# A change to a kernel

A Trainium2 kernel in Tile for eight cores. Each change is traced through the code before it is run; then its result is given, and at the end why.

## The inputs

From the reference program:

~~~python
kernel_name = 'mk_sandwich_d1_jaxref_r8_9ef7e9'
~~~

The reference program's inputs, by name, type and shape, before any split over the cores:

~~~text
L0_attn_x: bfloat16 [16, 512, 128]
L0_attn_w_qkv: bfloat16 [384, 128]
L0_attn_b_qkv: bfloat16 [384]
L0_attn_w_g1: bfloat16 [8, 128]
L0_attn_b_g1: bfloat16 [8]
L0_attn_w_g2: bfloat16 [128, 8]
L0_attn_b_g2: bfloat16 [128]
L0_attn_w_out: bfloat16 [128, 128]
L0_attn_b_out: bfloat16 [128]
L0_attn_ln_g: bfloat16 [128]
L0_attn_ln_b: bfloat16 [128]
L0_ffn_router_w: bfloat16 [8, 128]
L0_ffn_rg: bfloat16 [8, 128, 512]
L0_ffn_ru: bfloat16 [8, 128, 512]
L0_ffn_rd: bfloat16 [8, 512, 128]
L0_ffn_sg: bfloat16 [128, 1024]
L0_ffn_su: bfloat16 [128, 1024]
L0_ffn_sd: bfloat16 [1024, 128]
~~~

## The kernel

This version passes the check below.

~~~python
import math
import numpy as np
import concourse.bass as bass
from concourse import mybir
F32 = mybir.dt.float32
BF = mybir.dt.bfloat16
FH = mybir.dt.float16
ALU = mybir.AluOpType
ACT = mybir.ActivationFunctionType
AX = mybir.AxisListType
ENG = mybir.EngineType
RG = [list(range(8))]
CAP = 1280
SET_LN = "natural_log_exp_and_others"
SET_EXP = "exp_and_others"
SET_SILU = "silu_and_others"
POOL_STEPS = (1, 3, 20, 23, 26)
def input_shard_spec():
    return {"L0_attn_x": (("core_a", "core_b", "hbm"), None, None)}
def _pack(parts):
    off, cols, n = {}, [], 0
    for k, v in parts.items():
        off[k] = (n, v.shape[1])
        n += v.shape[1]
        cols.append(v)
    return np.concatenate(cols, 1).astype(np.float16), off
def _consts():
    q = np.arange(128)
    early = {"ident": np.eye(128)}
    sel = np.zeros((128, 3, 128))
    sel[0, 0] = 1
    sel[2, 1] = 1
    sel[3, 2] = 1
    early["sel"] = sel.reshape(128, 384)
    early["ltm"] = np.tile(np.r_[np.ones(8), np.zeros(8)], (128, 1))
    late = {"hmask": ((q[:, None] // 8) == (q[None, :] // 8)) * 1.0}
    late["L"] = (q[:, None] < q[None, :]) * 1.0
    late["iota"] = np.tile(np.repeat(np.arange(64) + 1, 8), (128, 1))
    return _pack(early), _pack(late)
def kernel(tc, ins, outs):
    nc = tc.nc
    early, late = _consts()
    with (
        tc.sbuf_pool(name="sb", bufs=1) as sb,
        tc.sbuf_pool(name="wk", bufs=4) as wk,
        tc.psum_pool(name="ps", bufs=2) as pp,
        nc.allow_low_precision(reason="small integer counts are exact in fp16"),
    ):
        def ps(tag, shape, dt=F32):
            return pp.tile(shape, dt, tag="ps" + tag, name="ps" + tag)
        def st(shape, dt, name):
            return sb.tile(shape, dt, name=name)
        with tc.manual_schedule(engines={ENG.Activation}):
            env = _attention(tc, ins, st, wk, ps, early, late)
        with tc.manual_schedule(engines={ENG.Activation, ENG.PE}):
            _ffn(tc, ins, outs[0], st, wk, ps, env)
class Env:
    pass
def _attention(tc, ins, st, wk, ps, early, late):
    nc = tc.nc
    V, S, P, T = nc.vector, nc.scalar, nc.gpsimd, nc.tensor
    (earr, eoff), (larr, loff) = early, late
    e_dram = nc.inline_tensor(earr, name="c_early")
    l_dram = nc.inline_tensor(larr, name="c_late")
    pid = V.partition_id()
    env = Env()
    xsrc = ins["L0_attn_x"].rearrange("j (p u g) f -> u (j p) (g f)", p=64, u=2)
    xs = [st([128, 4, 128], BF, f"xs{h}") for h in range(2)]
    for h, eng in enumerate((nc.sync, nc.scalar)):
        eng.dma_start(out=xs[h][:].rearrange("p g f -> p (g f)"), in_=xsrc[h])
    ce = st([128, earr.shape[1]], FH, "ce")
    nc.sync.dma_start(out=ce[:], in_=e_dram[:])
    def load(name, shape, src, eng=nc.sync, dt=BF):
        t = st(shape, dt, name)
        eng.dma_start(out=t[:], in_=src)
        return t
    warm = st([128, 128], FH, "warm")
    P.memset(warm[:], 0.0)
    wqkv = load("wqkv", [128, 3, 128], ins["L0_attn_w_qkv"][:, :].rearrange("(t o) h -> o t h", t=3), nc.scalar)
    brow = st([7, 128], BF, "brow")
    P.dma_start(out=brow[0:3, :], in_=ins["L0_attn_b_qkv"][:].rearrange("(t o) -> t o", t=3))
    for n, k in enumerate(["b_out", "b_g2", "ln_g", "ln_b"]):
        P.dma_start(out=brow[3 + n:4 + n, :], in_=ins["L0_attn_" + k][:].unsqueeze(0))
    wg2 = load("wg2", [128, 8], ins["L0_attn_w_g2"][:, :])
    wg1 = load("wg1", [8, 128], ins["L0_attn_w_g1"][:, :])
    bg1 = load("bg1", [8, 1], ins["L0_attn_b_g1"][:].unsqueeze(1))
    wout = load("wout", [128, 128], ins["L0_attn_w_out"][:, :])
    rw = load("rw", [8, 128], ins["L0_ffn_router_w"][:, :])
    cl = load("cl", [128, larr.shape[1]], l_dram[:], dt=FH)
    env.sg = load("sg", [128, 1024], ins["L0_ffn_sg"][:, :])
    env.su = load("su", [128, 1024], ins["L0_ffn_su"][:, :])
    env.sd = load("sd", [128, 8, 128], ins["L0_ffn_sd"][:, :].rearrange("(p c) f -> p c f", c=8))
    env.rg = load("rg", [128, 8, 512], ins["L0_ffn_rg"][:, :, :].rearrange("e h i -> h e i"))
    env.ru = load("ru", [128, 8, 512], ins["L0_ffn_ru"][:, :, :].rearrange("e h i -> h e i"))
    env.rd = load("rd", [128, 8, 4, 128], ins["L0_ffn_rd"][:, :, :].rearrange("e (p c) f -> p e c f", c=4))
    def C(k):
        if k in eoff:
            o, n = eoff[k]
            return ce[:, o:o + n]
        o, n = loff[k]
        return cl[:, o:o + n]
    env.C = C
    ident = C("ident")
    selc = C("sel").rearrange("p (t q) -> p t q", t=3)
    def cst(val, name, shape=(128, 1), dt=F32):
        t = st(list(shape), dt, name)
        P.memset(t[:], val)
        return t
    epsc = cst(1e-5, "epsc")
    eps2 = cst(float(np.finfo(np.float32).eps), "eps2")
    lnk = cst(-math.log(128.0), "lnk")
    onesb = cst(1.0, "onesb", (128, 2), BF)
    env.epsc, env.eps2 = epsc, eps2
    S.preload_act_table_set(SET_LN)
    def stats(src, name):
        s6 = st([128, 4, 6], F32, name + "_st")
        mv = st([128, 4, 2], F32, name + "_mv")
        for g in range(4):
            V.bn_stats(s6[:, g, :], src(g))
        for g in range(4):
            V.bn_aggr(mv[:, g, :], s6[:, g, :])
        return mv
    def rstd(dst, src, bias, scale=1.0, ebias=None):
        kw = {} if ebias is None else {"bias": ebias}
        S.activation(dst, src, ACT.Ln, bias=bias, scale=scale)
        S.activation(dst, dst, ACT.Exp, scale=-0.5, **kw)
    env.stats, env.rstd = stats, rstd
    mv1, rs1 = [], []
    for h in range(2):
        mv1.append(stats(lambda g: xs[h][:, g, :], f"l1{h}"))
        r = st([128, 4], F32, f"rs1{h}")
        rstd(r[:], mv1[h][:, :, 1], epsc[:])
        rs1.append(r)
    S.preload_act_table_set(SET_EXP)
    identb = st([128, 128], BF, "identb")
    V.tensor_copy(identb[:], ident)
    wT_ps = ps("M", [128, 3, 128], BF)
    for t in (1, 0, 2):
        T.transpose(wT_ps[:, t, :], wqkv[:, t, :], identb[:])
    wT = st([128, 3, 128], BF, "wT")
    V.tensor_copy(wT[:], wT_ps[:])
    xnT = []
    for h in range(2):
        xn = st([128, 4, 128], FH, f"xn{h}")
        tp = ps("G", [128, 4, 128], FH)
        for g in range(4):
            V.tensor_scalar(xn[:, g, :], xs[h][:, g, :], mv1[h][:, g, 0:1], rs1[h][:, g:g + 1], ALU.subtract, ALU.mult)
            T.transpose(tp[:, g, :], xn[:, g, :], ident)
        xt = st([128, 4, 128], FH, f"xnT{h}")
        if h == 0:
            S.copy(xt[:], tp[:])
        else:
            V.tensor_copy(xt[:], tp[:])
        xnT.append(xt)
    mx = st([128, 2, 2], F32, "mx")
    for h in range(2):
        kp = ps("U", [128, 4, 128])
        T.matmul(kp[:], wT[:, 1, :], xnT[h][:], start=True, stop=True)
        V.tensor_reduce(mx[:, :, h], kp[:].rearrange("c g (j t) -> c j g t", j=2), AX.XY, ALU.max)
    nm = st([128, 2], FH, "nm")
    V.tensor_reduce(nm[:], mx[:], AX.X, ALU.max, negate=True)
    nmb = st([128, 2, 64], FH, "nmb")
    V.tensor_copy(nmb[:], nm[:].unsqueeze(2).to_broadcast([128, 2, 64]))
    sm_ps = ps("M", [128, 256], BF)
    T.transpose(sm_ps[0:8, 0:128], wg2[:], identb[:])
    T.transpose(sm_ps[:, 128:136], rw[:], identb[0:8, 0:8])
    T.transpose(sm_ps[:, 136:143], brow[:], identb[0:7, 0:7])
    wg2T = st([8, 128], BF, "wg2T")
    V.tensor_copy(wg2T[:], sm_ps[0:8, 0:128])
    env.rwT = st([128, 8], BF, "rwT")
    V.tensor_copy(env.rwT[:], sm_ps[:, 128:136])
    bcol = st([128, 7], F32, "bcol")
    V.tensor_copy(bcol[:], sm_ps[:, 136:143])
    wg_ps = ps("M", [128, 136])
    T.matmul(wg_ps[:, 0:128], wg1[:], wg2T[:], start=True, stop=True)
    T.matmul(wg_ps[:, 128:129], wg2T[:], bg1[:], start=True, stop=True)
    wgT = st([128, 128], FH, "wgT")
    V.tensor_copy(wgT[:], wg_ps[:, 0:128])
    gbh = st([128, 1], F32, "gbh")
    V.tensor_tensor(gbh[:], wg_ps[:, 128:129], bcol[:, 4:5], ALU.add)
    V.tensor_scalar(gbh[:], gbh[:], 0.5, None, ALU.mult)
    kbs = []
    for h in range(2):
        kb = ps("L", [128, 4, 128])
        for g in range(4):
            T.matmul(kb[:, g, :], xnT[h][:, g, :], wT[:, 1, :], start=(g == 0), stop=False, skip_group_check=True)
        kbs.append(kb)
    th1 = []
    for h in range(2):
        gp = ps("G", [128, 4, 128])
        T.matmul(gp[:], wgT[:], xnT[h][:], start=True, stop=True)
        th = wk.tile([128, 4, 128], FH, name="th")
        S.activation(th[:], gp[:], ACT.Tanh, bias=gbh[:], scale=0.5)
        t1 = st([128, 4, 128], FH, f"th1{h}")
        V.tensor_scalar(t1[:], th[:], 1.0, None, ALU.add)
        th1.append(t1)
    ek = []
    for h in range(2):
        T.matmul(kbs[h][:], nmb[:].rearrange("c j t -> c (j t)"), ident.unsqueeze(1).to_broadcast([128, 4, 128]), start=False, stop=True, skip_group_check=True)
        e = st([128, 4, 128], FH, f"ek{h}")
        S.activation(e[:], kbs[h][:], ACT.Exp)
        ek.append(e)
    v1 = []
    for h in range(2):
        v = st([128, 4, 132], FH, f"v1{h}")
        P.memset(v[:, :, 128:132], 1.0 / 32)
        vp = ps("U", [128, 4, 128])
        for g in range(4):
            T.matmul(vp[:, g, :], xnT[h][:, g, :], wT[:, 2, :], start=True, stop=True)
        V.tensor_copy(v[:, :, 0:128], vp[:])
        v1.append(v)
    qs = []
    for h in range(2):
        qp = ps("G", [128, 4, 128])
        T.matmul(qp[:], brow[:], selc[0:7, 0:1, :].to_broadcast([7, 4, 128]), start=True, stop=False)
        T.matmul(qp[:], wT[:, 0, :], xnT[h][:], start=False, stop=True)
        tq = wk.tile([128, 4, 128], FH, name="tq")
        S.activation(tq[:], qp[:], ACT.Tanh, scale=0.5)
        q = st([128, 4, 128], FH, f"qs{h}")
        V.scalar_tensor_tensor(q[:], tq[:], 1.0, qp[:], ALU.add, ALU.mult)
        qs.append(q)
    S.preload_act_table_set(SET_LN)
    hmask = C("hmask")
    bv_ps = ps("M", [128, 128])
    T.matmul(bv_ps[:], selc[0:7, 1, :], brow[:], start=True, stop=True)
    bvm = st([128, 128], F32, "bvm")
    V.tensor_tensor(bvm[:], bv_ps[:], hmask, ALU.mult)
    bvr = st([128, 1], F32, "bvr")
    V.tensor_reduce(bvr[:], bvm[:], AX.X, ALU.add)
    V.tensor_scalar(bvr[:], bvr[:], 1.0 / 128, None, ALU.mult)
    V.tensor_scalar(bvm[:], bvm[:], bvr[:], 32.0, ALU.subtract, ALU.mult)
    kvc = st([128, 2, 128], FH, "kvc")
    km = st([128, 2, 128], F32, "km")
    kr = st([128, 2], F32, "kr")
    rc = st([128, 2], F32, "rc")
    kv = [ps("U", [128, 132]) for _ in range(2)]
    for g in range(8):
        for j in range(2):
            sl = slice(64 * j, 64 * j + 64)
            T.matmul(kv[j][:, 0:130], ek[g // 4][sl, g % 4, :], v1[g // 4][sl, g % 4, 0:130], start=(g == 0), stop=(g == 7))
    for j in range(2):
        V.reciprocal(rc[:, j:j + 1], kv[j][:, 128:129])
        V.scalar_tensor_tensor(km[:, j, :], kv[j][:, 0:128], rc[:, j:j + 1], hmask, ALU.mult, ALU.mult)
    V.tensor_reduce(kr[:], km[:], AX.X, ALU.add)
    V.tensor_scalar(kr[:], kr[:], 1.0 / 128, None, ALU.mult)
    for j in range(2):
        V.scalar_tensor_tensor(kvc[:, j, :], km[:, j, :], kr[:, j:j + 1], bvm[:], ALU.subtract, ALU.add)
    wo_ps = ps("M", [128, 128], BF)
    T.transpose(wo_ps[:], wout[:], identb[:])
    wo_m = st([128, 1], F32, "wo_m")
    V.tensor_reduce(wo_m[:], wo_ps[:], AX.X, ALU.add)
    V.tensor_scalar(wo_m[:], wo_m[:], 1.0 / 128, None, ALU.mult)
    woc = st([128, 128], F32, "woc")
    V.tensor_scalar(woc[:], wo_ps[:], wo_m[:], None, ALU.subtract)
    W1 = st([128, 128], FH, "W1")
    P.tensor_scalar(W1[:], woc[:], bcol[:, 5:6], None, ALU.mult)
    W2 = st([128, 128], FH, "W2")
    P.tensor_scalar(W2[:], woc[:], bcol[:, 6:7], 0.5, ALU.mult, ALU.mult)
    bm = st([7, 1], F32, "bm")
    V.tensor_reduce(bm[:], brow[:], AX.X, ALU.add)
    V.tensor_scalar(bm[:], bm[:], 1.0 / 128, None, ALU.mult)
    browc = st([7, 128], FH, "browc")
    V.tensor_scalar(browc[:], brow[:], bm[:], None, ALU.subtract)
    Bp = []
    for h in range(2):
        b = ps("L", [128, 4, 128])
        T.matmul(b[:], selc[0:7, 2, :], browc[:].unsqueeze(1).to_broadcast([7, 4, 128]), start=True, stop=False, skip_group_check=True)
        for g in range(4):
            T.matmul(b[:, g, :], th1[h][:, g, :], W2[:], start=False, stop=(g == 3), skip_group_check=True)
        bs = st([128, 4, 128], F32, f"Bs{h}")
        S.copy(bs[:], b[:])
        Bp.append(bs)
    ops, sqs = [], []
    for h in range(2):
        op = ps("G", [128, 4, 128])
        for j in range(2):
            T.matmul(op[:, :, 64 * j:64 * j + 64], kvc[:, j, :], qs[h][:, :, 64 * j:64 * j + 64], start=(j == 0), stop=(j == 1), skip_group_check=True)
        sq = wk.tile([128, 4, 128], BF, name="sq")
        S.activation(sq[:], op[:], ACT.Square)
        ops.append(op)
        sqs.append(sq)
    x1, aa, sss = [], [], []
    for h in range(2):
        vps = ps("M", [128, 4])
        for g in range(4):
            T.matmul(vps[:, g:g + 1], sqs[h][:, g, :], onesb[:, 0:1], start=True, stop=True)
        r0 = st([128, 4], F32, f"r0{h}")
        rstd(r0[:], vps[:], epsc[:], 1.0 / (128 * 4096), lnk[:])
        u = wk.tile([128, 4, 128], FH, name="u")
        V.tensor_tensor(u[:], ops[h][:], th1[h][:], ALU.mult)
        Ap = ps("U", [128, 4, 128])
        for g in range(4):
            T.matmul(Ap[:, g, :], u[:, g, :], W1[:], start=True, stop=True)
        a = st([128, 4, 128], F32, f"a{h}")
        for g in range(4):
            V.scalar_tensor_tensor(a[:, g, :], Ap[:, g, :], r0[:, g:g + 1], Bp[h][:, g, :], ALU.mult, ALU.add)
        aa.append(a)
    for h in range(2):
        ss = st([128, 4], F32, f"ss{h}")
        for g in range(4):
            dump = wk.tile([128, 128], BF, name="dump")
            S.activation(dump[:], aa[h][:, g, :], ACT.Square, accum_out=ss[:, g:g + 1])
        r1 = st([128, 4], F32, f"r1{h}")
        rstd(r1[:], ss[:], epsc[:], 1.0 / 128)
        x = st([128, 4, 128], F32, f"x1{h}")
        for g in range(4):
            V.scalar_tensor_tensor(x[:, g, :], aa[h][:, g, :], r1[:, g:g + 1], xs[h][:, g, :], ALU.mult, ALU.add)
        x1.append(x)
    env.x1 = x1
    lt = st([128, 8], F32, "lt")
    o = eoff["ltm"][0]
    V.tensor_copy(lt[:], ce[:, bass.ds(o + 8 - pid, 8)])
    env.AB = st([128, 8, 128], FH, "AB")
    for d in range(8):
        P.tensor_scalar(env.AB[:, d, :], ident, lt[:, d:d + 1], None, ALU.mult)
    P.tensor_tensor(env.AB[:], env.AB[:], C("L").unsqueeze(1).to_broadcast([128, 8, 128]), ALU.add)
    wps = ps("M", [128, 128])
    for _ in range(60):
        T.matmul(wps[:], warm[:], warm[:], start=True, stop=True)
    return env
def _ffn(tc, ins, out, st, wk, ps, env):
    nc = tc.nc
    V, S, P, T = nc.vector, nc.scalar, nc.gpsimd, nc.tensor
    C, stats, rstd = env.C, env.stats, env.rstd
    ident = C("ident")
    xr = [st([128, 4, 128], F32, f"xr{h}") for h in range(2)]
    with tc.collective(replica_groups=RG, shared_outs=[xr[0][:], xr[1][:]], sems=2) as cc:
        inc = [0, 0]
        for h in range(2):
            inc[h] += cc.remote_dma_broadcast_einops(
                xr[h][:].rearrange("p g f -> p (g f)"), env.x1[h][:].rearrange("p g f -> p (g f)"),
                remote_sem=cc.sems[h], rearrange="R (j i S) f -> S (R j i) f", sizes={"j": 2, "i": 8})
        for h in range(2):
            cc.wait_inc(cc.sems[h], inc[h], acquire=[xr[h][:]])
    rs2 = st([128, 8], F32, "rs2")
    rr = st([128, 8], F32, "rr")
    nb2 = st([128, 8], F32, "nb2")
    mv2, h2, hT = [], [], []
    for h in range(2):
        mv2.append(stats(lambda g: xr[h][:, g, :], f"l2{h}"))
        rstd(rs2[:, 4 * h:4 * h + 4], mv2[h][:, :, 1], env.epsc[:])
    for h in range(2):
        r = rs2[:, 4 * h:4 * h + 4]
        V.scalar_tensor_tensor(nb2[:, 4 * h:4 * h + 4], mv2[h][:, :, 0], -1.0, r, ALU.mult, ALU.mult)
        t = st([128, 4, 128], FH, f"h2{h}")
        tp = ps("M", [128, 4, 128], FH)
        for g in range(4):
            gg = 4 * h + g
            if g < 3:
                V.tensor_scalar(t[:, g, :], xr[h][:, g, :], mv2[h][:, g, 0:1], rs2[:, gg:gg + 1], ALU.subtract, ALU.mult)
            else:
                S.activation(t[:, g, :], xr[h][:, g, :], ACT.Identity, bias=nb2[:, gg:gg + 1], scale=rs2[:, gg:gg + 1])
            T.transpose(tp[:, g, :], t[:, g, :], ident)
        h2.append(t)
        t = st([128, 4, 128], FH, f"hT{h}")
        if h == 0:
            S.copy(t[:], tp[:])
        else:
            V.tensor_copy(t[:], tp[:])
        hT.append(t)
        P.tensor_tensor(rr[:, 4 * h:4 * h + 4], r, r, ALU.mult)
        P.tensor_tensor(rr[:, 4 * h:4 * h + 4], rr[:, 4 * h:4 * h + 4], mv2[h][:, :, 1], ALU.mult)
    rstd(rr[:], rr[:], env.eps2[:])
    S.preload_act_table_set(SET_SILU)
    lp = ps("M", [128, 8, 8])
    for g in range(8):
        T.matmul(lp[:, g, :], hT[g // 4][:, g % 4, :], env.rwT[:], start=True, stop=True)
    sgv = env.sg[:].rearrange("h (m c) -> h c m", c=8)
    suv = env.su[:].rearrange("h (m c) -> h c m", c=8)
    rgv = env.rg[:].rearrange("h e (m c) -> h e c m", c=4)
    ruv = env.ru[:].rearrange("h e (m c) -> h e c m", c=4)
    hs = [st([128, 8, 512], BF, f"hs{h}") for h in range(2)]
    xg = [st([128, 8, 2, 64], FH, f"xg{h}") for h in range(2)]
    hrs, gus = {}, {}
    def gate_up(n):
        if n >= 32:
            return
        gp, up = ps("G", [128, 512]), ps("U", [128, 512])
        gus[n] = gp, up
        h, c = (n % 16) // 8, n % 8
        if n < 16:
            mv = hT[h][:].rearrange("f g q -> f (g q)")
            T.matmul(gp[:], sgv[:, c, :], mv, start=True, stop=True)
            T.matmul(up[:], suv[:, c, :], mv, start=True, stop=True)
        else:
            mv = xg[h][:, c].rearrange("f a s -> f (a s)")
            for o, w in ((gp, rgv), (up, ruv)):
                for k in range(4):
                    T.matmul(o[:, 128 * k:128 * k + 128], w[:, c, k, :], mv, start=True, stop=True)
    def glu(n):
        h, c = (n % 16) // 8, n % 8
        if n < 16:
            dst = hs[h][:, c, :]
        else:
            hrs[n] = wk.tile([128, 4, 128], BF, name="hr")
            dst = hrs[n][:].rearrange("i c s -> i (c s)")
        gp, up = gus.pop(n)
        si = wk.tile([128, 512], BF, name="si")
        S.activation(si[:], gp[:], ACT.Silu)
        if n in POOL_STEPS:
            ub = wk.tile([128, 512], BF, name="ub")
            S.copy(ub[:], up[:])
            P.tensor_tensor(dst, si[:], ub[:], ALU.mult)
        else:
            V.tensor_tensor(dst, si[:], up[:], ALU.mult)
    gate_up(0)
    gate_up(1)
    lg = st([128, 8, 8], F32, "lg")
    V.tensor_copy(lg[:], lp[:])
    m1 = st([128, 8], F32, "m1")
    m2 = st([128, 8], F32, "m2")
    e1 = st([128, 8, 8], F32, "e1")
    l2 = st([128, 8, 8], F32, "l2")
    bc = lambda t: t.unsqueeze(2).to_broadcast([128, 8, 8])
    V.tensor_reduce(m1[:], lg[:], AX.X, ALU.max)
    V.tensor_tensor(e1[:], lg[:], bc(m1[:]), ALU.is_equal)
    V.scalar_tensor_tensor(l2[:], e1[:], -1e30, lg[:], ALU.mult, ALU.add)
    V.tensor_reduce(m2[:], l2[:], AX.X, ALU.max)
    sel = st([128, 4, 2, 8], FH, "sel")
    self_ = sel[:].rearrange("q a t e -> q (a t) e")
    V.tensor_tensor(self_, lg[:], bc(m2[:]), ALU.is_ge)
    rsum = st([128, 8], FH, "rsum")
    V.tensor_reduce(rsum[:], self_.rearrange("q g e -> q e g"), AX.X, ALU.add)
    rall = st([128, 8, 8], FH, "rall")
    with tc.collective(replica_groups=RG, shared_outs=[rall[:]], sems=1) as cc:
        (recv,) = cc.sems
        n = cc.remote_dma_broadcast_einops(rall[:], rsum[:], remote_sem=recv, repeat="R p e -> S p R e")
        cc.wait_inc(recv, n, acquire=[rall[:]])
    dd = st([128, 8], F32, "dd")
    thw = st([128, 8], F32, "thw")
    w2 = st([128, 8], F32, "w2")
    wd = st([128, 8, 8], FH, "wd")
    wa = st([128, 8, 8], F32, "wa")
    pps = ps("M", [128, 4, 2, 8])
    posS = st([128, 8, 8], F32, "posS")
    rk = ps("M", [128, 8, 8])
    posm = st([128, 8, 8], FH, "posm")
    oh = [st([128, 64, 8], FH, f"oh{g}") for g in range(8)]
    ohw = [st([128, 64, 8], FH, f"ohw{g}") for g in range(8)]
    ohts = [st([128, 2, 8, 128], FH, f"oht{h}") for h in range(2)]
    eos = [st([128, 8, 128], BF, f"eo{h}") for h in range(2)]
    racc = st([128, 8, 128], FH, "racc")
    P.memset(racc[:], 0.0)
    fps = [ps("L", [128, 2, 2, 128]) for _ in range(2)]
    eps_ = {}
    def combine_weights():
        P.tensor_tensor(dd[:], m1[:], m2[:], ALU.subtract)
        P.tensor_tensor(dd[:], dd[:], rr[:], ALU.mult)
        S.activation(thw[:], dd[:], ACT.Tanh, scale=0.5)
        P.tensor_scalar(w2[:], thw[:], -0.5, 0.5, ALU.mult, ALU.add)
        P.tensor_tensor(wa[:], self_, bc(w2[:]), ALU.mult)
        P.tensor_tensor(e1[:], e1[:], bc(thw[:]), ALU.mult)
        P.tensor_tensor(wd[:], wa[:], e1[:], ALU.add)
    def slots():
        L = C("L")
        T.matmul(pps[:], L, sel[:, :, 0:1, :].to_broadcast([128, 4, 2, 8]), start=True, stop=False, skip_group_check=True)
        T.matmul(pps[:], L, sel[:, :, 1:2, :].to_broadcast([128, 4, 2, 8]), start=False, stop=False, skip_group_check=True)
        T.matmul(pps[:, :, 1, :], ident, sel[:, :, 0, :], start=False, stop=True, skip_group_check=True)
        V.scalar_tensor_tensor(posS[:], pps[:].rearrange("q a t e -> q (a t) e"), 1.0, self_, ALU.add, ALU.mult)
        for g in range(7):
            T.matmul(rk[:, g + 1:8, :], ident, self_[:, g:g + 1, :].to_broadcast([128, 7 - g, 8]), start=(g == 0), stop=False, skip_group_check=True)
    def ranks():
        for d in range(8):
            T.matmul(rk[:], env.AB[:, d, :], rall[:, d:d + 1, :].to_broadcast([128, 8, 8]), start=False, stop=(d == 7), skip_group_check=True)
        V.scalar_tensor_tensor(posm[:], rk[:], float(CAP), posS[:], ALU.is_lt, ALU.mult)
    def onehot(gs):
        for g in gs:
            V.tensor_tensor(oh[g][:], C("iota").rearrange("q (s e) -> q s e", e=8), posm[:, g:g + 1, :].to_broadcast([128, 64, 8]), ALU.is_equal)
    def weighted(gs):
        for g in gs:
            P.tensor_tensor(ohw[g][:], oh[g][:], wd[:, g:g + 1, :].to_broadcast([128, 64, 8]), ALU.mult)
    def dispatch(a):
        h, a2 = a // 2, a % 2
        xp = ps("M", [128, 64, 8])
        for t in range(2):
            T.matmul(xp[:], h2[h][:, 2 * a2 + t, :], oh[2 * a + t][:], start=(t == 0), stop=(t == 1))
        src = xp[:].rearrange("f s e -> f e s")
        if a2 == 0:
            V.tensor_copy(xg[h][:, :, a2, :], src)
        else:
            S.copy(xg[h][:, :, a2, :], src)
    def transposed(h, t, eh):
        tp = ps("M", [128, 4, 128], FH)
        for e4 in range(4):
            for a2 in range(2):
                T.transpose(tp[64 * a2:64 * a2 + 64, e4, :], ohw[4 * h + 2 * a2 + t][:, :, 4 * eh + e4], ident)
        dst = ohts[h][:, t, 4 * eh:4 * eh + 4, :]
        if eh:
            S.copy(dst, tp[:])
        else:
            V.tensor_copy(dst, tp[:])
    def residual_init():
        rav = racc[:].rearrange("q (h a t) f -> q a h t f", h=2, a=2)
        for a2 in range(2):
            T.matmul(fps[a2][:], ident, rav[:, a2], start=True, stop=False, skip_group_check=True)
    def shared_down(h, g, cs):
        for c in cs:
            T.matmul(fps[g // 2][:, h, g % 2, :], hs[h][:, c, 128 * g:128 * g + 128], env.sd[:, c, :], start=False, stop=False, skip_group_check=True)
    def down(n):
        h, e = (n % 16) // 8, n % 8
        if e % 4 == 0:
            eps_[h] = ps("M", [128, 4, 128])
        ep = eps_[h]
        for c in range(4):
            T.matmul(ep[:, e % 4, :], hrs[n][:, c, :], env.rd[:, e, c, :], start=(c == 0), stop=(c == 3))
        if e % 4 == 3:
            dst = eos[h][:, e - 3:e + 1, :]
            if e == 3:
                S.copy(dst, ep[:])
            else:
                V.tensor_copy(dst, ep[:])
    every = [st([128, 8, 512], BF, f"every{h}") for h in range(2)]
    ov = out[:, :, :].rearrange("b (i s u g) f -> u (b i) s (g f)", i=8, s=8, u=2)
    def combine(h):
        for t in range(2):
            for e in range(8):
                for a2 in range(2):
                    sl = slice(64 * a2, 64 * a2 + 64)
                    T.matmul(fps[a2][:, h, t, :], ohts[h][sl, t, e, :], eos[h][sl, e, :], start=False, stop=(e == 7), skip_group_check=True)
    def finish(h):
        fp = lambda g: fps[g // 2][:, h, g % 2, :]
        mv3 = stats(fp, f"l3{h}")
        rs3 = st([128, 4], F32, f"rs3{h}")
        if h == 0:
            ve = st([128, 4], F32, "ve")
            P.tensor_scalar(ve[:], mv3[:, :, 1], 1e-5, None, ALU.add)
            P.tensor_tensor(rs3[:], ve[:], mhalf[:], ALU.pow)
        else:
            rstd(rs3[:], mv3[:, :, 1], env.epsc[:])
        nb = st([128, 4], F32, f"nb3{h}")
        V.scalar_tensor_tensor(nb[:], mv3[:, :, 0], -1.0, rs3[:], ALU.mult, ALU.mult)
        y = st([128, 4, 128], F32, f"y{h}")
        ob = st([128, 4, 128], BF, f"ob{h}")
        for g in range(4):
            S.activation(y[:, g, :], fp(g), ACT.Identity, bias=nb[:, g:g + 1], scale=rs3[:, g:g + 1])
            V.tensor_tensor(ob[:, g, :], y[:, g, :], xr[h][:, g, :], ALU.add)
        with tc.collective(replica_groups=RG, shared_outs=[every[h][:]], sems=1) as cc:
            (recv,) = cc.sems
            n = cc.remote_dma_broadcast_einops(every[h][:], ob[:].rearrange("p g f -> p (g f)"), remote_sem=recv, repeat="R p f -> S p R f")
            cc.wait_inc(recv, n, acquire=[every[h][:]])
        nc.sync.dma_start(out=ov[h], in_=every[h][:])
    mhalf = st([128, 4], F32, "mhalf")
    P.memset(mhalf[:], -0.5)
    slots()
    for n in range(32):
        glu(n)
        if n == 3:
            combine_weights()
        if n == 4:
            ranks()
            onehot(range(4))
        if n in (5, 6):
            onehot(range(2 * n - 6, 2 * n - 4))
        if n == 6:
            weighted(range(8))
        if n == 8:
            residual_init()
        if n in (7, 8, 10, 11):
            dispatch({7: 0, 8: 1, 10: 2, 11: 3}[n])
        if 8 <= n < 24:
            m = n - 8
            shared_down(m // 8, (m % 8) // 2, range(4 * (m % 2), 4 * (m % 2) + 4))
        if n >= 17:
            down(n - 1)
        if n in (18, 19, 20, 21):
            transposed(0, (n - 18) // 2, n % 2)
        if n in (24, 25, 26, 27):
            transposed(1, (n - 24) // 2, n % 2)
        if n == 26:
            combine(0)
        gate_up(n + 2)
        if n == 27:
            finish(0)
    S.preload_act_table_set(SET_LN)
    down(31)
    combine(1)
    finish(1)
~~~

## The check

Each version is built for the chip and then run in the instruction-level simulator with its race detector on. The run must end, and the outputs must be finite and agree with the reference within bounds. A version can fail by a data race, a semaphore race, a deadlock, NaN or inf, wrong values, a read of memory that it has not written, or a refusal by the build. The simulator fills memory that was never written with NaN and refuses most reads of bytes that still belong to an earlier tile. Tile gives a tile its slot at its first write; tiles of one tag take their slots in the order in which the code first writes them, while other ready work may be reordered; a deadlock over slots is found when the kernel is built.

## Change 1, to the kernel above

~~~diff
--- before.py
+++ after.py
@@ -14,7 +14,8 @@
 SET_LN = "natural_log_exp_and_others"
 SET_EXP = "exp_and_others"
 SET_SILU = "silu_and_others"
-POOL_STEPS = (1, 3, 20, 23, 26)
+POOL_STEPS = (1, 4, 7, 21, 24, 27)
+WARM = (48, 64, 16)
 def input_shard_spec():
     return {"L0_attn_x": (("core_a", "core_b", "hbm"), None, None)}
 def _pack(parts):
@@ -43,11 +44,11 @@
     with (
         tc.sbuf_pool(name="sb", bufs=1) as sb,
         tc.sbuf_pool(name="wk", bufs=4) as wk,
-        tc.psum_pool(name="ps", bufs=2) as pp,
+        tc.psum_pool(name="ps", bufs=1) as pp,
         nc.allow_low_precision(reason="small integer counts are exact in fp16"),
     ):
         def ps(tag, shape, dt=F32):
-            return pp.tile(shape, dt, tag="ps" + tag, name="ps" + tag)
+            return pp.tile(shape, dt, tag="ps" + tag, name="ps" + tag, bufs={"G": 2, "U": 3, "M": 3}[tag])
         def st(shape, dt, name):
             return sb.tile(shape, dt, name=name)
         with tc.manual_schedule(engines={ENG.Activation}):
@@ -76,6 +77,10 @@
         return t
     warm = st([128, 128], FH, "warm")
     P.memset(warm[:], 0.0)
+    env.warm = warm
+    wps = ps("U", [128, 128])
+    for _ in range(WARM[0]):
+        T.matmul(wps[:], warm[:], warm[:], start=True, stop=True)
     wqkv = load("wqkv", [128, 3, 128], ins["L0_attn_w_qkv"][:, :].rearrange("(t o) h -> o t h", t=3), nc.scalar)
     brow = st([7, 128], BF, "brow")
     P.dma_start(out=brow[0:3, :], in_=ins["L0_attn_b_qkv"][:].rearrange("(t o) -> t o", t=3))
@@ -154,7 +159,7 @@
         xnT.append(xt)
     mx = st([128, 2, 2], F32, "mx")
     for h in range(2):
-        kp = ps("U", [128, 4, 128])
+        kp = ps("M", [128, 4, 128])
         T.matmul(kp[:], wT[:, 1, :], xnT[h][:], start=True, stop=True)
         V.tensor_reduce(mx[:, :, h], kp[:].rearrange("c g (j t) -> c j g t", j=2), AX.XY, ALU.max)
     nm = st([128, 2], FH, "nm")
@@ -181,7 +186,7 @@
     V.tensor_scalar(gbh[:], gbh[:], 0.5, None, ALU.mult)
     kbs = []
     for h in range(2):
-        kb = ps("L", [128, 4, 128])
+        kb = ps("U", [128, 4, 128])
         for g in range(4):
             T.matmul(kb[:, g, :], xnT[h][:, g, :], wT[:, 1, :], start=(g == 0), stop=False, skip_group_check=True)
         kbs.append(kb)
@@ -204,7 +209,7 @@
     for h in range(2):
         v = st([128, 4, 132], FH, f"v1{h}")
         P.memset(v[:, :, 128:132], 1.0 / 32)
-        vp = ps("U", [128, 4, 128])
+        vp = ps("M", [128, 4, 128])
         for g in range(4):
             T.matmul(vp[:, g, :], xnT[h][:, g, :], wT[:, 2, :], start=True, stop=True)
         V.tensor_copy(v[:, :, 0:128], vp[:])
@@ -263,7 +268,7 @@
     V.tensor_scalar(browc[:], brow[:], bm[:], None, ALU.subtract)
     Bp = []
     for h in range(2):
-        b = ps("L", [128, 4, 128])
+        b = ps("U", [128, 4, 128])
         T.matmul(b[:], selc[0:7, 2, :], browc[:].unsqueeze(1).to_broadcast([7, 4, 128]), start=True, stop=False, skip_group_check=True)
         for g in range(4):
             T.matmul(b[:, g, :], th1[h][:, g, :], W2[:], start=False, stop=(g == 3), skip_group_check=True)
@@ -314,9 +319,6 @@
     for d in range(8):
         P.tensor_scalar(env.AB[:, d, :], ident, lt[:, d:d + 1], None, ALU.mult)
     P.tensor_tensor(env.AB[:], env.AB[:], C("L").unsqueeze(1).to_broadcast([128, 8, 128]), ALU.add)
-    wps = ps("M", [128, 128])
-    for _ in range(60):
-        T.matmul(wps[:], warm[:], warm[:], start=True, stop=True)
     return env
 def _ffn(tc, ins, out, st, wk, ps, env):
     nc = tc.nc
@@ -332,39 +334,44 @@
                 remote_sem=cc.sems[h], rearrange="R (j i S) f -> S (R j i) f", sizes={"j": 2, "i": 8})
         for h in range(2):
             cc.wait_inc(cc.sems[h], inc[h], acquire=[xr[h][:]])
+    def warm(n):
+        w = ps("U", [128, 128])
+        for _ in range(n):
+            T.matmul(w[:], env.warm[:], env.warm[:], start=True, stop=True)
+    mhalf = st([128, 8], F32, "mhalf")
+    P.memset(mhalf[:], -0.5)
+    def pow_rstd(dst, src, eps, name):
+        n = dst.shape[-1]
+        ve = st([128, n], F32, name)
+        P.tensor_scalar(ve[:], src, eps, None, ALU.add)
+        P.tensor_tensor(dst, ve[:], mhalf[:, 0:n], ALU.pow)
     rs2 = st([128, 8], F32, "rs2")
     rr = st([128, 8], F32, "rr")
-    nb2 = st([128, 8], F32, "nb2")
     mv2, h2, hT = [], [], []
-    for h in range(2):
+    lp = ps("M", [128, 8, 8])
+    warm(WARM[1])
+    def norm(h):
+        r = rs2[:, 4 * h:4 * h + 4]
         mv2.append(stats(lambda g: xr[h][:, g, :], f"l2{h}"))
-        rstd(rs2[:, 4 * h:4 * h + 4], mv2[h][:, :, 1], env.epsc[:])
-    for h in range(2):
-        r = rs2[:, 4 * h:4 * h + 4]
-        V.scalar_tensor_tensor(nb2[:, 4 * h:4 * h + 4], mv2[h][:, :, 0], -1.0, r, ALU.mult, ALU.mult)
+        if h == 0:
+            rstd(r, mv2[h][:, :, 1], env.epsc[:])
+            S.preload_act_table_set(SET_SILU)
+        else:
+            pow_rstd(r, mv2[h][:, :, 1], 1e-5, "ve2")
         t = st([128, 4, 128], FH, f"h2{h}")
         tp = ps("M", [128, 4, 128], FH)
         for g in range(4):
-            gg = 4 * h + g
-            if g < 3:
-                V.tensor_scalar(t[:, g, :], xr[h][:, g, :], mv2[h][:, g, 0:1], rs2[:, gg:gg + 1], ALU.subtract, ALU.mult)
-            else:
-                S.activation(t[:, g, :], xr[h][:, g, :], ACT.Identity, bias=nb2[:, gg:gg + 1], scale=rs2[:, gg:gg + 1])
+            V.tensor_scalar(t[:, g, :], xr[h][:, g, :], mv2[h][:, g, 0:1], rs2[:, 4 * h + g:4 * h + g + 1], ALU.subtract, ALU.mult)
             T.transpose(tp[:, g, :], t[:, g, :], ident)
         h2.append(t)
         t = st([128, 4, 128], FH, f"hT{h}")
-        if h == 0:
-            S.copy(t[:], tp[:])
-        else:
-            V.tensor_copy(t[:], tp[:])
+        V.tensor_copy(t[:], tp[:])
         hT.append(t)
         P.tensor_tensor(rr[:, 4 * h:4 * h + 4], r, r, ALU.mult)
         P.tensor_tensor(rr[:, 4 * h:4 * h + 4], rr[:, 4 * h:4 * h + 4], mv2[h][:, :, 1], ALU.mult)
-    rstd(rr[:], rr[:], env.eps2[:])
-    S.preload_act_table_set(SET_SILU)
-    lp = ps("M", [128, 8, 8])
-    for g in range(8):
-        T.matmul(lp[:, g, :], hT[g // 4][:, g % 4, :], env.rwT[:], start=True, stop=True)
+    def logits(h):
+        for g in range(4):
+            T.matmul(lp[:, 4 * h + g, :], hT[h][:, g, :], env.rwT[:], start=True, stop=True)
     sgv = env.sg[:].rearrange("h (m c) -> h c m", c=8)
     suv = env.su[:].rearrange("h (m c) -> h c m", c=8)
     rgv = env.rg[:].rearrange("h e (m c) -> h e c m", c=4)
@@ -403,8 +410,13 @@
             P.tensor_tensor(dst, si[:], ub[:], ALU.mult)
         else:
             V.tensor_tensor(dst, si[:], up[:], ALU.mult)
-    gate_up(0)
-    gate_up(1)
+    norm(0)
+    for n in range(2):
+        gate_up(n)
+    norm(1)
+    logits(0)
+    logits(1)
+    pow_rstd(rr[:], rr[:], float(np.finfo(np.float32).eps), "verr")
     lg = st([128, 8, 8], F32, "lg")
     V.tensor_copy(lg[:], lp[:])
     m1 = st([128, 8], F32, "m1")
@@ -439,10 +451,8 @@
     ohw = [st([128, 64, 8], FH, f"ohw{g}") for g in range(8)]
     ohts = [st([128, 2, 8, 128], FH, f"oht{h}") for h in range(2)]
     eos = [st([128, 8, 128], BF, f"eo{h}") for h in range(2)]
-    racc = st([128, 8, 128], FH, "racc")
-    P.memset(racc[:], 0.0)
-    fps = [ps("L", [128, 2, 2, 128]) for _ in range(2)]
-    eps_ = {}
+    shs = [st([128, 4, 128], FH, f"shs{h}") for h in range(2)]
+    sps, eps_, fpt = {}, {}, {}
     def combine_weights():
         P.tensor_tensor(dd[:], m1[:], m2[:], ALU.subtract)
         P.tensor_tensor(dd[:], dd[:], rr[:], ALU.mult)
@@ -489,13 +499,13 @@
             S.copy(dst, tp[:])
         else:
             V.tensor_copy(dst, tp[:])
-    def residual_init():
-        rav = racc[:].rearrange("q (h a t) f -> q a h t f", h=2, a=2)
-        for a2 in range(2):
-            T.matmul(fps[a2][:], ident, rav[:, a2], start=True, stop=False, skip_group_check=True)
-    def shared_down(h, g, cs):
-        for c in cs:
-            T.matmul(fps[g // 2][:, h, g % 2, :], hs[h][:, c, 128 * g:128 * g + 128], env.sd[:, c, :], start=False, stop=False, skip_group_check=True)
+    def shared_down(h, g):
+        if g == 0:
+            sps[h] = ps("M", [128, 4, 128])
+        for c in range(8):
+            T.matmul(sps[h][:, g, :], hs[h][:, c, 128 * g:128 * g + 128], env.sd[:, c, :], start=(c == 0), stop=(c == 7))
+        if g == 3:
+            S.copy(shs[h][:], sps[h][:])
     def down(n):
         h, e = (n % 16) // 8, n % 8
         if e % 4 == 0:
@@ -511,20 +521,21 @@
                 V.tensor_copy(dst, ep[:])
     every = [st([128, 8, 512], BF, f"every{h}") for h in range(2)]
     ov = out[:, :, :].rearrange("b (i s u g) f -> u (b i) s (g f)", i=8, s=8, u=2)
-    def combine(h):
-        for t in range(2):
-            for e in range(8):
-                for a2 in range(2):
-                    sl = slice(64 * a2, 64 * a2 + 64)
-                    T.matmul(fps[a2][:, h, t, :], ohts[h][sl, t, e, :], eos[h][sl, e, :], start=False, stop=(e == 7), skip_group_check=True)
+    def combine(h, a2, es):
+        if (h, a2) not in fpt:
+            fpt[h, a2] = ps(("MU", "GU")[h][a2], [128, 2, 128])
+            T.matmul(fpt[h, a2][:], ident, shs[h][:, 2 * a2:2 * a2 + 2, :], start=True, stop=False, skip_group_check=True)
+        fp = fpt[h, a2]
+        sl = slice(64 * a2, 64 * a2 + 64)
+        for e in es:
+            for t in range(2):
+                T.matmul(fp[:, t, :], ohts[h][sl, t, e, :], eos[h][sl, e, :], start=False, stop=(e == 7), skip_group_check=True)
     def finish(h):
-        fp = lambda g: fps[g // 2][:, h, g % 2, :]
+        fp = lambda g: fpt[h, g // 2][:, g % 2, :]
         mv3 = stats(fp, f"l3{h}")
         rs3 = st([128, 4], F32, f"rs3{h}")
         if h == 0:
-            ve = st([128, 4], F32, "ve")
-            P.tensor_scalar(ve[:], mv3[:, :, 1], 1e-5, None, ALU.add)
-            P.tensor_tensor(rs3[:], ve[:], mhalf[:], ALU.pow)
+            pow_rstd(rs3[:], mv3[:, :, 1], 1e-5, "ve3")
         else:
             rstd(rs3[:], mv3[:, :, 1], env.epsc[:])
         nb = st([128, 4], F32, f"nb3{h}")
@@ -539,39 +550,37 @@
             n = cc.remote_dma_broadcast_einops(every[h][:], ob[:].rearrange("p g f -> p (g f)"), remote_sem=recv, repeat="R p f -> S p R f")
             cc.wait_inc(recv, n, acquire=[every[h][:]])
         nc.sync.dma_start(out=ov[h], in_=every[h][:])
-    mhalf = st([128, 4], F32, "mhalf")
-    P.memset(mhalf[:], -0.5)
     slots()
     for n in range(32):
         glu(n)
+        gate_up(n + 2)
         if n == 3:
             combine_weights()
         if n == 4:
             ranks()
-            onehot(range(4))
-        if n in (5, 6):
-            onehot(range(2 * n - 6, 2 * n - 4))
-        if n == 6:
-            weighted(range(8))
-        if n == 8:
-            residual_init()
-        if n in (7, 8, 10, 11):
-            dispatch({7: 0, 8: 1, 10: 2, 11: 3}[n])
-        if 8 <= n < 24:
-            m = n - 8
-            shared_down(m // 8, (m % 8) // 2, range(4 * (m % 2), 4 * (m % 2) + 4))
+        if 4 <= n < 12:
+            onehot([n - 4])
+            weighted([n - 4])
+        if n in (7, 9, 12, 14):
+            dispatch({7: 0, 9: 1, 12: 2, 14: 3}[n])
+        if 9 <= n < 13:
+            shared_down(0, n - 9)
+        if 17 <= n < 21:
+            shared_down(1, n - 17)
         if n >= 17:
             down(n - 1)
-        if n in (18, 19, 20, 21):
-            transposed(0, (n - 18) // 2, n % 2)
-        if n in (24, 25, 26, 27):
+        if 19 <= n < 23:
+            transposed(0, (n - 19) // 2, (n - 19) % 2)
+        if 24 <= n < 28:
             transposed(1, (n - 24) // 2, n % 2)
+        if n == 25:
+            combine(0, 0, range(8))
         if n == 26:
-            combine(0)
-        gate_up(n + 2)
-        if n == 27:
+            combine(0, 1, range(8))
             finish(0)
     S.preload_act_table_set(SET_LN)
     down(31)
-    combine(1)
+    for es in (range(4), range(4, 8)):
+        for a2 in range(2):
+            combine(1, a2, es)
     finish(1)
~~~

### Trace

1. The diff, in order.
 - `POOL_STEPS` has new members; `WARM` is new.
 - The PSUM pool goes from `bufs=2` on four tags to per-tag `bufs` of G 2, U 3, M 3.
 - 48 warm matmuls go into a U tile at the head of `_attention`; the 60 at its end go.
 - `kp` and `vp` move U to M; `kb` and `b` move L to U.
 - `_ffn` gains `warm`, `mhalf` [128,8], `pow_rstd`, `norm(h)` and `logits(h)`; `nb2` goes.
 - `racc`, `fps` and `residual_init` go; `shs` and per-half `sps` and `fpt` arrive.
 - `combine(h, a2, es)` takes tags M, G and U.
 - In the loop, `gate_up(n + 2)` moves to right after `glu(n)`, and some other trips shift.

2. PSUM space and leftover tags. The largest tiles are [128,4,128] and [128,64,8] in fp32, 512 values or one 2 KiB bank. 2+3+3 = 8 banks, which is what the Trainium skill's PSUM page gives. Does any `ps("L")` survive, giving a KeyError? `kb`, `b` and `fps` were the three users; two moved and one is gone.

3. U in `_attention`, by first write: `wps`, `kb0`, `kb1`, `kv0`, `kv1`, `b0`, `b1`, `Ap0`, `Ap1`. Three slots hold `wps`, `kb0`, `kb1`. `kv0` can take the slot of `wps`, which nobody reads. `kv1` needs `kb0` freed by the Exp into `ek0`, which its own matmul needs anyway. `b0` takes `kb1`'s slot after `ek1`; `b1` takes one freed by the `kv` readers on Vector. Scalar runs in program order, but neither Exp depends on a later Scalar line. No cycle.

4. M in `_attention`: `wT_ps`, `kp0`, `kp1`, `sm_ps`, `wg_ps`, `vp0`, `vp1`, `bv_ps`, `wo_ps`, `vps0`, `vps1`. Each is evacuated by Vector or Scalar before anything it feeds, so three slots suffice. `env = Env()` stands above `env.warm = warm`, and `P.memset(warm[:], 0.0)` precedes the matmuls.

5. `pow_rstd`: is each operand legal and written? `P.tensor_scalar` reads `mv2[h][:, :, 1]`, in SBUF; GpSimd sees no PSUM. For `norm(1)` n = 4, `ve2` is [128,4] and `mhalf[:, 0:4]` matches. For `rr`, n = 8, both halves are written by `norm(0)` and `norm(1)` before the call. The value is (src+eps)^-0.5, the same as the Ln/Exp pair it replaces, with the same eps. `mhalf` is filled ahead of its first use and defined once. The names `ve2`, `verr`, `ve3` differ.

6. Activation tables. `norm(0)` runs Ln/Exp under SET_LN, left by `_attention`, then preloads SILU. Afterwards Scalar runs Silu, Tanh, copies and Identity until the SET_LN preload before `finish(1)`. No Ln falls between.

7. The PE order at the head of `_ffn` is fixed: warm, four transposes, `gate_up(0)`, `gate_up(1)`, transposes of half 1, logits, slots. `lp` is created first but first written in `logits(0)`, so M order is tp0, tp1, `lp`, `pps`, `rk`. `pps` takes a bank freed by an `hT` copy. `gate_up(0)` and `gate_up(1)` read only `hT[0]`, since n < 8; `gate_up(8)` comes at trip 6, after `norm(1)`.

8. Does moving `gate_up(n + 2)` up read `xg` too soon? `gate_up(16)` is at trip 14 and reads `xg[0]`, written by dispatches 0 and 1 at trips 7 and 9. `gate_up(24)` is at trip 22 and reads `xg[1]`, written at 12 and 14. `dispatch(0)` at 7 needs `oh[0]`, `oh[1]` from trips 4 and 5; `dispatch(3)` at 14 needs `oh[6]`, `oh[7]` from 10 and 11. `weighted` at 4 follows `combine_weights` at 3. `onehot([0])` follows `ranks()` within trip 4. All writers come first.

9. `shared_down(0, g)` at trips 9 to 12 reads `hs[0]`, finished by glu 0..7; half 1 at 17 to 20 reads glu 8..15. Each g starts its own group with `start=(c == 0)` in one bank. The skill's PSUM page says `first_mm` clears bits, not data, and the earlier column groups are already complete, so their sums stay. `S.copy` follows g = 3.

10. M in the late loop, where PE cannot be reordered. Trip 17: `sps[1]` and `ep` open. Trip 19: the third slot holds a transposed tile. Trip 20: `sps[1]` and `ep` both finish before the next transposed tile. Trip 25: `down(24)` opens a new `ep` living to trip 28; tp25; then `fpt[0,0]`. Trip 26: tp26 needs a slot while `ep` and `fpt[0,0]` live.

11. With strict rotation tp26 would fall on `ep`'s slot and deadlock. Is the choice rotational? In the passing version M had two slots: `ep` open from trip 17 to 20, tp18 in the other, then tp19. Rotation would have hung there, yet it passes, so any free slot serves. tp25's slot is free after its `S.copy`, traced at trip 25. Trip 27 reuses it once tp26 is copied by Vector.

12. U and G at trip 26: `gate_up(28)` holds U with `up27`; `fpt[0,1]` takes the third after `glu(26)` reads `up26`. At trip 27 `glu(27)` frees `gp27` for `gate_up(29)`. `finish(0)`'s Identity lines precede `glu(27)` on Scalar, but they wait on combines already issued and on `nb` and `rs3`, which Vector and GpSimd compute from those combines. At the tail, `fpt[1,0]` takes G after `glu(30)`, and `fpt[1,1]` takes U.

13. `combine` sums. `start=True` with `ident` and `shs[h][:, 2 * a2:2 * a2 + 2, :]` writes all 256 columns over 128 partitions; later matmuls add. Index g = 2·a2 + t matches `finish`'s `fpt[h, g // 2][:, g % 2, :]`. Could two row tiles meet in one bank? Each `fpt` has its own bank, and its K=64 matmuls keep to one half of the rows, after the full-height seed. `ohts[0]` is complete at trip 22, `eos[0]` at 24, `shs[0]` at 12, all before trip 25; half 1 is done at 27, `down(31)` and 20.

14. SBUF: `racc` (2 KiB) is replaced by two `shs` of 1 KiB, so growth is negligible. `hr`, `si` and `ub` keep four slots, and `hrs[n]` is read one trip later.

15. The forecast is a pass. The riskiest new access is tp26 in M beside the live `ep` and `fpt[0,0]`; the `S.copy(dst, tp[:])` of trip 25 frees the third bank. What remains is the per-tag `bufs` argument, whose handling no printed line shows, and fp16 rounding of `shs`, which is small.

Verdict before the run: it passes the check (chance of passing: 83 in 100).

### Result

The version passed the check.

## Why change 1 passed

A near version failed with a data race:

~~~text
concourse.bass_interp.WorkerRaceCondition: Worker process crashed during simulation: 1 (exit code 1), 2 (exit code 1), 3 (exit code 1), 4 (exit code 1), 5 (exit code 1), 6 (exit code 1), 7 (exit code 1), 8 (exit code 1)
[cut]
~~~

From that version to this one:

~~~diff
--- before.py
+++ after.py
@@ -524,20 +524,13 @@
     def combine(h, a2, es):
         if (h, a2) not in fpt:
-            if h == 0:
-                fpt[0, a2] = fpt[0, 0][0], 2 * a2
-            else:
-                fpt[1, a2] = ps("GU"[a2], [128, 2, 128]), 0
-            T.matmul(fpt[h, a2][0][:, fpt[h, a2][1]:fpt[h, a2][1] + 2, :], ident, shs[h][:, 2 * a2:2 * a2 + 2, :], start=(h == 1 or a2 == 0), stop=False, skip_group_check=True)
-        fp, o = fpt[h, a2]
+            fpt[h, a2] = ps(("MU", "GU")[h][a2], [128, 2, 128])
+            T.matmul(fpt[h, a2][:], ident, shs[h][:, 2 * a2:2 * a2 + 2, :], start=True, stop=False, skip_group_check=True)
+        fp = fpt[h, a2]
         sl = slice(64 * a2, 64 * a2 + 64)
         for e in es:
             for t in range(2):
-                T.matmul(fp[:, o + t, :], ohts[h][sl, t, e, :], eos[h][sl, e, :], start=False, stop=(e == 7), skip_group_check=True)
-    def combine_first():
-        f = ps("M", [128, 4, 128])
-        fpt[0, 0] = f, 0
-        T.matmul(f[:, 0:2, :], ident, shs[0][:, 0:2, :], start=True, stop=False, skip_group_check=True)
+                T.matmul(fp[:, t, :], ohts[h][sl, t, e, :], eos[h][sl, e, :], start=False, stop=(e == 7), skip_group_check=True)
     def finish(h):
-        fp = lambda g: fpt[h, g // 2][0][:, fpt[h, g // 2][1] + g % 2, :]
+        fp = lambda g: fpt[h, g // 2][:, g % 2, :]
         mv3 = stats(fp, f"l3{h}")
         rs3 = st([128, 4], F32, f"rs3{h}")
@@ -582,5 +575,4 @@
             transposed(1, (n - 24) // 2, n % 2)
         if n == 25:
-            combine_first()
             combine(0, 0, range(8))
         if n == 26:
~~~

It holds because, after its full-height seed, each output tile of the routed sum is fed by the K=64 matmuls of one row tile only. In `combine`, `sl = slice(64 * a2, 64 * a2 + 64)` makes the `a2 = 0` matmuls use array rows 0 to 63 and the `a2 = 1` matmuls rows 64 to 127. The Trainium skill's PSUM page says different row tiles may not access one PSUM bank at the same time, and that software must ensure it. Queue order alone does not.

The line that keeps them apart is `fpt[h, a2] = ps(("MU", "GU")[h][a2], [128, 2, 128])`: M and U for half 0, G and U for half 1, and two live tiles share no bank.

The near version differs there. `fpt[0, a2] = fpt[0, 0][0], 2 * a2` put both row tiles of half 0 into the one [128, 4, 128] tile of `combine_first`, 512 fp32 values or one 2 KiB bank, at different columns. Disjoint columns do not help under the bank rule. Its run ended in a data race; the cut message names no pair, so likely the pair is a matmul of `combine(0, 0, range(8))` and one of `combine(0, 1, range(8))`. The kernel before the change was protected by `fps[a2]`, one bank per `a2`. No run on a chip is shown for either version.

The trace in hindsight. The forecast was right. Step 13 decided it: it asked whether two row tiles meet in one bank and closed the question with one `fpt` tile per half and `a2`. Recounted: 2 + 3 + 3 = 8 banks; `ep` opened by `down(24)` at trip 25 lives until `down(27)` at trip 28; `transposed(0, ...)` ends at trip 22 and `eos[0]` at trip 24.

Step 15 ranked the M slot of tp26 as the riskiest access, whereas the near version's failure points to the row tiles of step 13. Step 11 inferred free-slot allocation from the earlier kernel's two M slots. The pass settles that inference for this schedule, the per-tag `bufs` argument, and that the fp16 rounding of `shs` stays within the check's bounds.

To carry over. When a change regroups PSUM accumulators fed by K=64 matmuls, list for each bank which partition halves the operands start on, and check that matmuls from different row tiles of one tiling mode do not write the same quadrant of that bank without a wait or an explicit drain between them, even at disjoint columns.
